# Row normalization of x plus the adjacency product with dropout-masked x

A Trainium2 kernel in raw Bass, and a series of changes to it. Each change is traced through the code, then its result is given.

The sync engine streams 256 chunks of the adjacency matrix through a 16-slot ring, while the scalar engine's queue loads `x` and `u` in four pieces that the vector engine masks and scales into `x_drop`. For each of 8 groups of 1024 output rows the tensor engine accumulates 32 chunks into one PSUM bank, `acc`. The scalar engine copies `acc` to `acc_sb`, and the tensor engine transposes it into `back`. The vector engine adds `x`, takes row statistics and normalizes into `normed`; the scalar engine supplies the square root and stores the group. Semaphores, most of them with counts that grow with the group index, order the handovers between engines and between dependent vector operations.

## The reference

~~~python
import numpy as np
import jax
import jax.numpy as jnp
def _softmax(x, axis=-1):
    return jax.nn.softmax(x, axis=axis)
def _gelu(x):
    return jax.nn.gelu(x, approximate=True)
def _silu(x):
    return jax.nn.silu(x)
def _sigmoid(x):
    return jax.nn.sigmoid(x)
def _layernorm(x, axis=-1, eps=1e-05):
    m = jnp.mean(x, axis=axis, keepdims=True)
    v = jnp.var(x, axis=axis, keepdims=True)
    return (x - m) / jnp.sqrt(v + eps)
def _scatter_add(tgt, idx, src, axis=0):
    return tgt.at[idx].add(src)
def _segment_sum(src, seg, n):
    return jax.ops.segment_sum(src, seg, n)
kernel_name = 'mk_adj_resnorm_d1_adj_r2_46d33d'
def setup_inputs(seed: int=0):
    np.random.seed(seed)
    _w = jnp.asarray
    def _rec_inputs():
        import jax
        import jax.numpy as jnp
        _gk = jax.random.key(seed)
        x = -0.000929 + 1 * jax.random.normal(jax.random.fold_in(_gk, 1), (8192, 64), jnp.float32)
        _a = jax.random.bernoulli(jax.random.fold_in(_gk, 2), 0.000488281, (8192, 8192))
        _a = jnp.logical_or(_a, jnp.swapaxes(_a, -1, -2))
        _a = jnp.logical_or(_a, jnp.eye(8192, dtype=bool))
        _af = _a.astype(jnp.float32)
        _af = _af * jax.random.uniform(jax.random.fold_in(_gk, 3), (8192, 8192), jnp.float32, 0.05, 1)
        adj = _af
        return (x, adj)
    x, adj = _rec_inputs()
    def _L0_gnn_setup():
        import jax, jax.numpy as jnp
        import numpy as np
        P_DROP = 0.1
        key = jax.random.key(seed)
        k1, k2, k3 = jax.random.split(key, 3)
        N, D = (8192, 64)
        x = jax.random.normal(k1, (N, D), dtype=jnp.float32)
        adj = jax.random.uniform(k2, (N, N), dtype=jnp.float32)
        u = jax.random.uniform(k3, (N, D), dtype=jnp.float32)
        return {'x': x, 'adj': adj, 'u': u}
    _L0_gnn_all = _L0_gnn_setup()
    _L0_gnn_in = {k: v for k, v in _L0_gnn_all.items() if k in ('u',)}
    del _L0_gnn_all
    return {'x': x, 'adj': adj, 'L0_gnn_u': _L0_gnn_in['u']}
def reference(x, adj, L0_gnn_u):
    import jax
    import jax.numpy as jnp
    def _L0_gnn_ref(x, adj, u):
        import jax, jax.numpy as jnp
        import numpy as np
        P_DROP = 0.1
        keep = (u >= P_DROP).astype(x.dtype)
        x_drop = x * keep / (1.0 - P_DROP)
        return jnp.matmul(adj, x_drop)
    x = _layernorm(x + _L0_gnn_ref(x, adj, L0_gnn_u), axis=-1)
    return x
_drawn_inputs = setup_inputs
def setup_inputs(seed=0):
    import zlib
    import numpy as np
    out = dict(_drawn_inputs(seed))
    spreads = {}
    factors = {}
    for name, (base, spread) in spreads.items():
        noise = np.random.default_rng([zlib.crc32(name.encode()), seed]).standard_normal(out[name].shape)
        drawn = base * np.exp(spread * noise) if base else spread * noise
        out[name] = jnp.asarray(drawn.astype(out[name].dtype))
    for name, factor in factors.items():
        out[name] = (out[name] * factor).astype(out[name].dtype)
    return out
~~~

## The kernel

This version passes the check below.

~~~python
import concourse.bass as bass
from concourse import mybir
from contextlib import ExitStack
N = 8192
D = 64
P = 128
KT = N // P
CG = 1024
HALF = CG // 2
G = N // CG
R = CG // P
TC = 2
NC = KT // TC
SLOTS = 16
PIECES = 4
PT = KT // PIECES
PIECE = PT * D
P_DROP = 0.1
EPS = 1e-5
def build(nc: bass.Bass, x: bass.AP, adj: bass.AP, u: bass.AP, out: bass.AP):
    fp32 = mybir.dt.float32
    ALU = mybir.AluOpType
    ACT = mybir.ActivationFunctionType
    x_rows = x.rearrange("(p t) d -> p (t d)", p=P)
    u_rows = u.rearrange("(p t) d -> p (t d)", p=P)
    out_rows = out.rearrange("(p t) d -> p (t d)", p=P)
    with ExitStack() as ctx:
        def sb(name, shape):
            return ctx.enter_context(nc.sbuf_tensor(name, shape, fp32))
        def sem(name):
            return ctx.enter_context(nc.semaphore(name))
        adj_ring = sb("adj_ring", [P, SLOTS, TC * CG])
        x_nat = sb("x_nat", [P, KT * D])
        u_nat = sb("u_nat", [P, KT * D])
        x_drop = sb("x_drop", [P, KT * D])
        identity = sb("identity", [P, P])
        acc_sb = sb("acc_sb", [P, HALF])
        summed = sb("summed", [P, R * D])
        stats = sb("stats", [P, R, 6])
        gap = sb("gap", [P, R])
        within = sb("within", [P, R])
        between = sb("between", [P, R])
        squares = sb("squares", [P, R])
        twice_mean = sb("twice_mean", [P, R])
        mean = sb("mean", [P, R])
        eps = sb("eps", [P, 1])
        std = sb("std", [P, R])
        rstd = sb("rstd", [P, R])
        normed = sb("normed", [P, R * D])
        acc = ctx.enter_context(nc.psum_tensor("acc", [P, HALF], fp32))
        back = [ctx.enter_context(nc.psum_tensor(f"back{b}", [P, HALF], fp32)) for b in range(2)]
        chunk_loaded = [sem(f"chunk_loaded{s}") for s in range(SLOTS)]
        chunk_used = sem("chunk_used")
        x_loaded = [sem(f"x_loaded{i}") for i in range(PIECES)]
        kept_ready = sem("kept_ready")
        drop_ready = sem("drop_ready")
        zeros_ready = sem("zeros_ready")
        identity_ready = sem("identity_ready")
        acc_ready = sem("acc_ready")
        acc_copied = sem("acc_copied")
        back_ready = sem("back_ready")
        sum_ready = sem("sum_ready")
        stats_ready = sem("stats_ready")
        gap_ready = sem("gap_ready")
        parts_ready = sem("parts_ready")
        between_ready = sem("between_ready")
        squares_ready = sem("squares_ready")
        eps_ready = sem("eps_ready")
        std_ready = sem("std_ready")
        rstd_ready = sem("rstd_ready")
        normed_ready = sem("normed_ready")
        out_stored = sem("out_stored")
        block = ctx.enter_context(nc.Block())
        @block.sync
        def _(sp):
            for s in range(SLOTS):
                sp.dma_start(adj_ring[:, s, :], adj[s]).then_inc(chunk_loaded[s], 16)
            with sp.Fori(1, G * NC // SLOTS) as turn:
                for s in range(SLOTS):
                    sp.wait_ge(chunk_used, (turn - 1) * SLOTS + s + 1)
                    sp.dma_start(adj_ring[:, s, :], adj[turn * SLOTS + s]).then_inc(chunk_loaded[s], 16)
        @block.gpsimd
        def _(pool):
            nc.gpsimd.memset(eps[:], EPS).then_inc(eps_ready, 1)
            nc.gpsimd.memset(identity[:], 0.0).then_inc(zeros_ready, 1)
            pool.wait_ge(zeros_ready, 1)
            nc.gpsimd.affine_select(out=identity[:], in_=identity[:], compare_op=ALU.not_equal, fill=1.0,
                                    base=0, pattern=[[-1, P]], channel_multiplier=1).then_inc(identity_ready, 1)
        @block.scalar
        def _(act):
            for i in range(PIECES):
                cols = slice(i * PIECE, (i + 1) * PIECE)
                act.dma_start(x_nat[:, cols], x_rows[:, cols]).then_inc(x_loaded[i], 16)
                act.dma_start(u_nat[:, cols], u_rows[:, cols]).then_inc(x_loaded[i], 16)
            act.wait_ge(eps_ready, 1)
            with act.Fori(0, G) as g:
                act.wait_ge(acc_ready, g + 1)
                act.wait_ge(back_ready, g * 2)
                for b in range(2):
                    cols = slice(b * HALF // 2, (b + 1) * HALF // 2)
                    nc.scalar.copy(acc_sb[:, cols], acc[:, cols]).then_inc(acc_copied, 1)
                act.wait_ge(squares_ready, g + 1)
                nc.scalar.activation(std[:], squares[:], ACT.Sqrt, scale=1.0 / D, bias=eps[:]).then_inc(std_ready, 1)
                act.wait_ge(normed_ready, g + 1)
                act.dma_start(out_rows[:, bass.ds(g * (R * D), R * D)], normed[:]).then_inc(out_stored, 16)
            act.wait_ge(out_stored, 16 * G)
        @block.tensor
        def _(pe):
            pe.wait_ge(identity_ready, 1)
            with pe.Fori(0, G) as g:
                for k in range(NC):
                    if k * TC % PT == 0:
                        pe.wait_ge(drop_ready, k * TC // PT + 1)
                    slot = k % SLOTS
                    pe.wait_ge(chunk_loaded[slot], (g * (NC // SLOTS) + k // SLOTS + 1) * 16)
                    for tt in range(TC):
                        t = k * TC + tt
                        w = x_drop[:, t * D:(t + 1) * D]
                        for h in range(2):
                            m = adj_ring[:, slot, tt * CG + h * HALF:tt * CG + (h + 1) * HALF]
                            last = nc.tensor.matmul(acc[h * D:(h + 1) * D, :], w, m,
                                                    start=(t == 0), stop=(t == KT - 1))
                    last.then_inc(chunk_used, 1)
                pe.wait_ge(chunk_used, (g + 1) * NC)
                pe.sem_inc(acc_ready, 1)
                for b in range(2):
                    pe.wait_ge(acc_copied, g * 2 + b + 1)
                    pe.wait_ge(sum_ready, g * 2)
                    for c in range(2):
                        last = nc.tensor.transpose(back[b][:, c * P:(c + 1) * P],
                                                   acc_sb[:, (b * 2 + c) * P:(b * 2 + c + 1) * P], identity[:])
                    last.then_inc(back_ready, 1)
        @block.vector
        def _(dve):
            for i in range(PIECES):
                cols = slice(i * PIECE, (i + 1) * PIECE)
                dve.wait_ge(x_loaded[i], 32)
                nc.vector.scalar_tensor_tensor(out=x_drop[:, cols], in0=u_nat[:, cols], scalar=P_DROP,
                                               in1=x_nat[:, cols], op0=ALU.is_ge, op1=ALU.mult
                                               ).then_inc(kept_ready, 1)
                dve.wait_ge(kept_ready, i + 1)
                nc.vector.tensor_scalar(x_drop[:, cols], x_drop[:, cols], 1.0 / (1.0 - P_DROP), None,
                                        ALU.mult).then_inc(drop_ready, 1)
            with dve.Fori(0, G) as g:
                width = R * D // 2
                dve.wait_ge(normed_ready, g)
                for b in range(2):
                    dve.wait_ge(back_ready, g * 2 + b + 1)
                    cols = slice(b * width, (b + 1) * width)
                    nc.vector.tensor_tensor(summed[:, cols], back[b][:, 0:width],
                                            x_nat[:, bass.ds(g * (R * D) + b * width, width)],
                                            ALU.add).then_inc(sum_ready, 1)
                for r in range(R):
                    if r % (R // 2) == 0:
                        dve.wait_ge(sum_ready, g * 2 + r // (R // 2) + 1)
                    last = nc.vector.bn_stats(stats[:, r, :], summed[:, r * D:(r + 1) * D])
                last.then_inc(stats_ready, 1)
                m0, q0, m1, q1 = (stats[:, :, i] for i in (1, 2, 4, 5))
                dve.wait_ge(stats_ready, g + 1)
                nc.vector.tensor_tensor(gap[:], m0, m1, ALU.subtract).then_inc(gap_ready, 1)
                nc.vector.tensor_tensor(within[:], q0, q1, ALU.add)
                nc.vector.tensor_tensor(twice_mean[:], m0, m1, ALU.add).then_inc(parts_ready, 1)
                dve.wait_ge(gap_ready, g + 1)
                nc.vector.scalar_tensor_tensor(out=between[:], in0=gap[:], scalar=D / 4, in1=gap[:],
                                               op0=ALU.mult, op1=ALU.mult).then_inc(between_ready, 1)
                dve.wait_ge(parts_ready, g + 1)
                nc.vector.tensor_scalar(mean[:], twice_mean[:], 0.5, None, ALU.mult)
                dve.wait_ge(between_ready, g + 1)
                nc.vector.tensor_tensor(squares[:], within[:], between[:], ALU.add).then_inc(squares_ready, 1)
                dve.wait_ge(std_ready, g + 1)
                nc.vector.reciprocal(rstd[:], std[:]).then_inc(rstd_ready, 1)
                dve.wait_ge(rstd_ready, g + 1)
                dve.wait_ge(out_stored, g * 16)
                for r in range(R):
                    last = nc.vector.tensor_scalar(normed[:, r * D:(r + 1) * D], summed[:, r * D:(r + 1) * D],
                                                   mean[:, r:r + 1], rstd[:, r:r + 1],
                                                   ALU.subtract, ALU.mult)
                last.then_inc(normed_ready, 1)
def kernel(x, adj, L0_gnn_u):
    import numpy as np
    import concourse.bacc as bacc
    from concourse.bass_utils import run_bass_kernel_spmd
    x, adj, u = np.asarray(x), np.asarray(adj), np.asarray(L0_gnn_u)
    chunks = adj.reshape(P, G, R // 2, 2, P, NC, TC).transpose(1, 5, 4, 6, 3, 2, 0)
    chunks = np.ascontiguousarray(chunks).reshape(G * NC, P, TC * CG)
    arrays = {"x": x, "adj_chunks": chunks, "u": u}
    nc = bacc.Bacc("TRN2", target_bir_lowering=False, num_devices=1)
    args = [nc.dram_tensor(name, a.shape, mybir.dt.from_np(a.dtype), kind="ExternalInput").ap()
            for name, a in arrays.items()]
    out = nc.dram_tensor("out", (N, D), mybir.dt.float32, kind="ExternalOutput").ap()
    build(nc, *args, out)
    r = run_bass_kernel_spmd(nc, [arrays], core_ids=[0])
    return r.results[0]["out"]
~~~

## The check

Each version is built for the chip and then run in the instruction-level simulator with its race detector on. The run must end, and the outputs must be finite and agree with the reference within bounds. A version can fail by a data race (a PSUM bank conflict among them), a semaphore race, a deadlock, NaN or inf, wrong values, a read of memory that it has not written, or a refusal by the build. The simulator fills memory that was never written with NaN and refuses most reads of bytes that still belong to an earlier tile.

## Change 1, to the kernel above

~~~diff
--- before.py
+++ after.py
@@ -32,17 +32,13 @@
         adj_ring = sb("adj_ring", [P, SLOTS, TC * CG])
         x_nat = sb("x_nat", [P, KT * D])
         u_nat = sb("u_nat", [P, KT * D])
+        x_kept = sb("x_kept", [P, PIECE])
         x_drop = sb("x_drop", [P, KT * D])
         identity = sb("identity", [P, P])
         acc_sb = sb("acc_sb", [P, HALF])
         summed = sb("summed", [P, R * D])
         stats = sb("stats", [P, R, 6])
-        gap = sb("gap", [P, R])
-        within = sb("within", [P, R])
-        between = sb("between", [P, R])
-        squares = sb("squares", [P, R])
-        twice_mean = sb("twice_mean", [P, R])
-        mean = sb("mean", [P, R])
+        meanvar = sb("meanvar", [P, R, 2])
         eps = sb("eps", [P, 1])
         std = sb("std", [P, R])
         rstd = sb("rstd", [P, R])
@@ -61,10 +57,7 @@
         back_ready = sem("back_ready")
         sum_ready = sem("sum_ready")
         stats_ready = sem("stats_ready")
-        gap_ready = sem("gap_ready")
-        parts_ready = sem("parts_ready")
-        between_ready = sem("between_ready")
-        squares_ready = sem("squares_ready")
+        meanvar_ready = sem("meanvar_ready")
         eps_ready = sem("eps_ready")
         std_ready = sem("std_ready")
         rstd_ready = sem("rstd_ready")
@@ -99,8 +92,8 @@
                 for b in range(2):
                     cols = slice(b * HALF // 2, (b + 1) * HALF // 2)
                     nc.scalar.copy(acc_sb[:, cols], acc[:, cols]).then_inc(acc_copied, 1)
-                act.wait_ge(squares_ready, g + 1)
-                nc.scalar.activation(std[:], squares[:], ACT.Sqrt, scale=1.0 / D, bias=eps[:]).then_inc(std_ready, 1)
+                act.wait_ge(meanvar_ready, g + 1)
+                nc.scalar.activation(std[:], meanvar[:, :, 1], ACT.Sqrt, bias=eps[:]).then_inc(std_ready, 1)
                 act.wait_ge(normed_ready, g + 1)
                 act.dma_start(out_rows[:, bass.ds(g * (R * D), R * D)], normed[:]).then_inc(out_stored, 16)
             act.wait_ge(out_stored, 16 * G)
@@ -143,7 +136,6 @@
                                         ALU.mult).then_inc(drop_ready, 1)
             with dve.Fori(0, G) as g:
                 width = R * D // 2
-                dve.wait_ge(normed_ready, g)
                 for b in range(2):
                     dve.wait_ge(back_ready, g * 2 + b + 1)
                     cols = slice(b * width, (b + 1) * width)
@@ -155,25 +147,17 @@
                         dve.wait_ge(sum_ready, g * 2 + r // (R // 2) + 1)
                     last = nc.vector.bn_stats(stats[:, r, :], summed[:, r * D:(r + 1) * D])
                 last.then_inc(stats_ready, 1)
-                m0, q0, m1, q1 = (stats[:, :, i] for i in (1, 2, 4, 5))
                 dve.wait_ge(stats_ready, g + 1)
-                nc.vector.tensor_tensor(gap[:], m0, m1, ALU.subtract).then_inc(gap_ready, 1)
-                nc.vector.tensor_tensor(within[:], q0, q1, ALU.add)
-                nc.vector.tensor_tensor(twice_mean[:], m0, m1, ALU.add).then_inc(parts_ready, 1)
-                dve.wait_ge(gap_ready, g + 1)
-                nc.vector.scalar_tensor_tensor(out=between[:], in0=gap[:], scalar=D / 4, in1=gap[:],
-                                               op0=ALU.mult, op1=ALU.mult).then_inc(between_ready, 1)
-                dve.wait_ge(parts_ready, g + 1)
-                nc.vector.tensor_scalar(mean[:], twice_mean[:], 0.5, None, ALU.mult)
-                dve.wait_ge(between_ready, g + 1)
-                nc.vector.tensor_tensor(squares[:], within[:], between[:], ALU.add).then_inc(squares_ready, 1)
+                for r in range(R):
+                    last = nc.vector.bn_aggr(meanvar[:, r, :], stats[:, r, :])
+                last.then_inc(meanvar_ready, 1)
                 dve.wait_ge(std_ready, g + 1)
                 nc.vector.reciprocal(rstd[:], std[:]).then_inc(rstd_ready, 1)
                 dve.wait_ge(rstd_ready, g + 1)
                 dve.wait_ge(out_stored, g * 16)
                 for r in range(R):
                     last = nc.vector.tensor_scalar(normed[:, r * D:(r + 1) * D], summed[:, r * D:(r + 1) * D],
-                                                   mean[:, r:r + 1], rstd[:, r:r + 1],
+                                                   meanvar[:, r, 0:1], rstd[:, r:r + 1],
                                                    ALU.subtract, ALU.mult)
                 last.then_inc(normed_ready, 1)
 def kernel(x, adj, L0_gnn_u):
~~~

The change computes each row's mean and variance with `bn_aggr` into `meanvar` instead of separate vector operations, adds a buffer `x_kept`, and drops the vector engine's `normed_ready` wait at the top of each group. Two things are to be checked: whether `summed` and `meanvar` are rewritten only after the previous group's reads have finished, and whether `meanvar` holds the mean and variance that the unscaled `Sqrt` and the normalization need.

In group `g` the additions into `summed` wait for `back_ready` at `g * 2 + b + 1`. The tensor engine adds that count after transposes that stand behind `pe.wait_ge(acc_copied, g * 2 + b + 1)`. The scalar engine makes the copies only after `act.wait_ge(normed_ready, g + 1)` of the previous trip, where it needs `normed_ready` at `g`. The last of eight normalizations carries that increment, and the Trainium skill ("PSUM — Partial Sum Buffer") calls the vector queue strict FIFO, so the old reads of `summed` and `meanvar` are over. `bn_aggr` stands later still, and `dve.wait_ge(std_ready, g + 1)` closed the `Sqrt` read one trip earlier. Both rewrites are ordered.

Each `stats[:, r, :]` holds two records; the replaced lines took means at 1 and 4 and sums of squared deviations at 2 and 5, then applied `scale=1.0 / D`. After `dve.wait_ge(stats_ready, g + 1)`, `bn_aggr` folds them into a mean at index 0 and a variance at index 1. A variance is already divided by 64, so the unscaled `Sqrt` with `bias=eps[:]` is right, and the normalization subtracts `meanvar[:, r, 0:1]`.

Verdict: it passes the check.

Result: the version passed the check.

## Change 2, to the kernel above

~~~diff
--- before.py
+++ after.py
@@ -32,6 +32,7 @@
         adj_ring = sb("adj_ring", [P, SLOTS, TC * CG])
         x_nat = sb("x_nat", [P, KT * D])
         u_nat = sb("u_nat", [P, KT * D])
+        x_kept = sb("x_kept", [P, PIECE])
         x_drop = sb("x_drop", [P, KT * D])
         identity = sb("identity", [P, P])
         acc_sb = sb("acc_sb", [P, HALF])
@@ -135,15 +136,14 @@
             for i in range(PIECES):
                 cols = slice(i * PIECE, (i + 1) * PIECE)
                 dve.wait_ge(x_loaded[i], 32)
-                nc.vector.scalar_tensor_tensor(out=x_drop[:, cols], in0=u_nat[:, cols], scalar=P_DROP,
+                nc.vector.scalar_tensor_tensor(out=x_kept[:], in0=u_nat[:, cols], scalar=P_DROP,
                                                in1=x_nat[:, cols], op0=ALU.is_ge, op1=ALU.mult
                                                ).then_inc(kept_ready, 1)
                 dve.wait_ge(kept_ready, i + 1)
-                nc.vector.tensor_scalar(x_drop[:, cols], x_drop[:, cols], 1.0 / (1.0 - P_DROP), None,
+                nc.vector.tensor_scalar(x_drop[:, cols], x_kept[:], 1.0 / (1.0 - P_DROP), None,
                                         ALU.mult).then_inc(drop_ready, 1)
             with dve.Fori(0, G) as g:
                 width = R * D // 2
-                dve.wait_ge(normed_ready, g)
                 for b in range(2):
                     dve.wait_ge(back_ready, g * 2 + b + 1)
                     cols = slice(b * width, (b + 1) * width)
~~~

The change sends the masked input through a one-piece buffer `x_kept` before scaling it into `x_drop`, and removes the vector engine's `normed_ready` wait at the top of each group. Two things are to be checked: whether each piece's write of `x_kept` is ordered after the previous piece's read of it, and whether `summed` is rewritten only after the previous group's normalization has read it.

For each piece the masking operation writes `x_kept[:]`, the same 1024 columns all four times, and adds to `kept_ready`. After `dve.wait_ge(kept_ready, i + 1)` the scaling reads those columns and adds to `drop_ready`. Before piece 1 is masked, the vector engine has waited for `kept_ready` at 1, which covers piece 0's masking, and for `x_loaded[1]` at 32, which counts two loads. `drop_ready`, the only sign that piece 0's read is over, is waited on by the tensor engine alone. The second write of `x_kept` is therefore unordered against the first read of it, a data race. The Trainium skill ("VectorE: DVE Perf Modes") measures stale data for a read after a write on this engine, not for a write after a read; the check's ordering rule is what breaks.

The additions into `summed` wait on `back_ready`, which follows `acc_copied`, and the scalar engine's copies follow its previous trip's `act.wait_ge(normed_ready, g + 1)`. That place holds, but the race arises earlier, before the first group.

Verdict: it fails with a data race.

Result: the version failed with a data race.

~~~text
RaceCondition: Single-core race (core 0)
WRITE(x_kept) without proper synchronization with prior op READ(x_kept) which is DVE instruction #2, but this WRITE is only synchronized with DVE instructions through #1.
Prior Instruction I-485 : DVE TensorScalarPtr wait:S[kept_ready]>=1 out=[dt.float32@x_drop_set:[[4096, 128], [1, 1024]]] in=[dt.float32@x_kept_set:[[1024, 128], [1, 1024]], 1.1111111111111112] op0=AluOpType.mult reverse0=False op1=AluOpType.bypass reverse1=False apply_transpose=False is_tensor_scalar_addr=False is_scalar_tensor_tensor=False is_tensor_tensor_scan=False negate_second_output=False  update:S[drop_ready]++1
[cut]
~~~

## Change 3, to the kernel above

~~~diff
--- before.py
+++ after.py
@@ -143,7 +143,6 @@
                                         ALU.mult).then_inc(drop_ready, 1)
             with dve.Fori(0, G) as g:
                 width = R * D // 2
-                dve.wait_ge(normed_ready, g)
                 for b in range(2):
                     dve.wait_ge(back_ready, g * 2 + b + 1)
                     cols = slice(b * width, (b + 1) * width)
~~~

The change removes the vector engine's wait on `normed_ready` at the top of each group, so the additions into `summed` are preceded there by the `back_ready` waits. Two things are to be checked: whether the remaining waits order each group's writes of `summed` after the previous group's normalization has read it, and whether `normed` is rewritten only after the previous group's store has completed.

In group 1 the first addition into `summed` waits for `back_ready` at 3. The third increment follows transposes behind `pe.wait_ge(acc_copied, g * 2 + b + 1)`, which there needs `acc_copied` at 3. That third count comes from the scalar engine's first copy of group 1, made after `act.wait_ge(normed_ready, g + 1)` at the end of group 0 has seen 1. The last of group 0's eight normalizations adds that 1, and the strict FIFO vector queue puts the other seven before it. The same chain runs for every `g`: `back_ready` at `g * 2 + 1` implies `normed_ready` at `g`, which is what the removed line asked for. The rewrite of `summed` is ordered.

Each group issues one store, which adds 16 to `out_stored`, and the store of group `g` waits for `normed_ready` at `g + 1`. When the vector engine reaches `dve.wait_ge(out_stored, g * 16)`, at most `g` stores have been issued, so that count needs the full 16 of each. The store of group `g - 1` has read `normed` before the eight `tensor_scalar` writes begin.

Verdict: it passes the check.

Result: the version passed the check.
